# A change to a kernel

A Trainium2 kernel in raw Bass. Each change is traced through the code before it is run; then its result is given, and at the end why.

## The inputs

From the reference program:

~~~python
kernel_name = 'mk_decoder_postln_d4_seqx_r8_f91a09'
~~~

The reference program's inputs, by name, type and shape:

~~~text
x: float32 [16, 128, 256]
ctx_2048: float32 [16, 128, 256]
mask_BxS2_bk0: bool [16, 128]
L0_attn_Wq: float32 [256, 256]
L0_attn_Wk: float32 [256, 256]
L0_attn_Wv: float32 [256, 256]
L0_attn_Wo: float32 [256, 256]
L0_ffn_router_w: float32 [256, 16]
L0_ffn_router_b: float32 [16]
L0_ffn_expert_w: float32 [256, 256]
L0_ffn_expert_b: float32 [256]
L1_attn_w_qkvz: float32 [6144, 256]
L1_attn_w_ba: float32 [32, 256]
L1_attn_conv_w: float32 [4096, 4]
L1_attn_dt_bias: float32 [16]
L1_attn_A_log: float32 [16]
L1_attn_norm_weight: float32 [128]
L1_attn_w_out: float32 [256, 2048]
L1_xattn_time_decay: float32 [256]
L1_xattn_time_first: float32 [256]
L1_ffn_gate_w: float32 [16, 256]
L1_ffn_w_gate: float32 [16, 256, 176]
L1_ffn_w_up: float32 [16, 256, 176]
L1_ffn_w_down: float32 [16, 176, 256]
L1_ffn_sw_gate: float32 [256, 352]
L1_ffn_sw_up: float32 [256, 352]
L1_ffn_sw_down: float32 [352, 256]
L2_attn_wq: float32 [2048, 256]
L2_attn_wk: float32 [512, 256]
L2_attn_wv: float32 [512, 256]
L2_attn_wo: float32 [256, 2048]
L2_xattn_W_qkv: float32 [768, 256]
L2_xattn_W_o: float32 [256, 256]
L2_xattn_beta_q: float32 []
L2_xattn_beta_k: float32 []
L2_xattn_gate: float32 []
L2_xattn_log_tau: float32 []
L2_ffn_w_gate_up: float32 [1408, 256]
L2_ffn_w_down: float32 [256, 704]
L3_attn_w_qkv: float32 [256, 768]
L3_attn_b_qkv: float32 [768]
L3_attn_w_out: float32 [256, 256]
L3_attn_b_out: float32 [256]
L3_xattn_Wh: float32 [2, 128, 128]
L3_xattn_wg_w: float32 [256, 256]
L3_xattn_wo_w: float32 [256, 256]
L3_xattn_gn_gamma: float32 [256]
L3_xattn_gn_beta: float32 [256]
L3_ffn_w1: float32 [1024, 256]
L3_ffn_w2: float32 [256, 1024]
~~~

## The kernel

This version passes the check below. Parts that the changes do not touch are left out, as marked.

~~~python
from contextlib import ExitStack
import numpy as np
import concourse.bass as bass
from concourse import mybir
F32 = mybir.dt.float32
BF16 = mybir.dt.bfloat16
U32 = mybir.dt.uint32
I32 = mybir.dt.int32
U8 = mybir.dt.uint8
ALU = mybir.AluOpType
ACT = mybir.ActivationFunctionType
AX = mybir.AxisListType
B, S, D = 16, 128, 256
# ... lines 14 to 17 left out
class Shared:
    def __init__(self, nc, ctx, dram):
# ... lines 20 to 27 left out
        self.ident = sb("ident", [128, 128])
# ... lines 29 to 35 left out
        self.ps = ctx.enter_context(nc.psum_tensor("banks", [128, 8, 512], F32))
# ... lines 37 to 59 left out
def pe_turn_x(pe, g, ready, turned, turned_out, first=0, stop=None):
    nc = g.nc
    for n in range(first, stop or TURNS) if g.turn_next else ():
# ... lines 63 to 66 left out
        for t in range(GROUP):
            mm = nc.tensor.transpose(g.ps[:, n % 2, t * 128:(t + 1) * 128],
                                     g.x[:, t0 + t, c * 128:(c + 1) * 128], g.ident[:])
# ... lines 70 to 100 left out
def load_shared(nc, g, wait_context):
    with Layer(nc, "load") as L:
# ... lines 103 to 106 left out
        def _(sp):
            sp.dma_start(g.x[:], g.dram["x"].rearrange("b s d -> s b d")).then_inc(x_loaded, 16)
            sp.dma_start(g.ident[:], g.dram["ident"]).then_inc(x_loaded, 16)
# ... lines 110 to 117 left out
        def _(v):
            v.wait_ge(x_loaded, 32)
            nc.vector.tensor_copy(g.identb[:], g.ident[:]).then_inc(ready, B)
# ... lines 121 to 134 left out
HEADS, HD = 16, 16
# ... lines 136 to 144 left out
def narrow_attention(nc, g, name, rotary):
    HALF_HEADS = HEADS // 2
    with Layer(nc, name) as L:
# ... lines 148 to 166 left out
        probs = L.sb("probs", [128, HEADS, 128])
        probsT = L.sb("probsT", [128, HEADS, 128])
        rowmax = L.sb("rowmax", [128, HEADS])
        s = L.sem_set("loaded const mask_made biased staged proj qk_out rope_products roped packed "
                      "packed_out vals_moved scores maxed shifted exped probs_turned probs_out pv summed normed "
# ... lines 172 to 175 left out
        def half_banks(h):
            return by_head(ps[:, 2 * h:2 * h + 2, :])
        def heads(t, h):
            return t[:, h * HALF_HEADS:(h + 1) * HALF_HEADS, :]
# ... lines 180 to 204 left out
        def _(act):
# ... lines 206 to 218 left out
            def step(i, first, last):
# ... lines 220 to 223 left out
                for h in range(2):
                    act.wait_ge(s["shifted"], i * 2 + (h + 1))
                    A(heads(probs, h), heads(shifted, h), ACT.Exp, scale=HD ** -0.5 if rotary else 1.0).then_inc(s["exped"], 1)
                for h in range(2):
                    act.wait_ge(s["probs_turned"], i * 2 + (h + 1))
                    A(heads(probsT, h), half_banks(h), ACT.Copy).then_inc(s["probs_out"], 1)
# ... lines 230 to 239 left out
        def _(v):
# ... lines 241 to 260 left out
            def normalise(i):
                v.wait_ge(s["pv"], i + 1)
                V.reciprocal(rsum[:], psO[:, :, HD]).then_inc(s["summed"], 1)
                v.wait_ge(s["summed"], i + 1)
                V.tensor_tensor(o[:], psO[:, :, 0:HD], bc(rsum[:], 2, HD), ALU.mult).then_inc(s["normed"], 1)
            def add(i):
                v.wait_ge(s["out"], i + 1)
                V.tensor_tensor(g.x[:, i, :], ps[:, 7, D:2 * D], g.x[:, i, :], ALU.add).then_inc(s["added"], 1)
# ... lines 269 to 272 left out
            def shift(i, h):
                sc, sh = half_banks(h), heads(shifted, h)
                mx = rowmax[:, h * HALF_HEADS:(h + 1) * HALF_HEADS]
                at = i * 2 + (h + 1)
                v.wait_ge(s["scores"], at)
                if not rotary:
                    V.tensor_tensor(sh, sc, bc(maskf[:, 1, :], 1, HALF_HEADS), ALU.mult).then_inc(s["kept"], 1)
                    v.wait_ge(s["kept"], i * 4 + (2 * h + 1))
                    V.tensor_tensor(sh, sh, bc(maskf[:, 0, :], 1, HALF_HEADS), ALU.add).then_inc(s["kept"], 1)
# ... lines 282 to 286 left out
            def step(i, first, last):
                shift(i, 0)
                if not first:
                    normalise(i - 1)
# ... lines 291 to 303 left out
            normalise(B - 1)
# ... lines 305 to 308 left out
        def _(pe):
            mm_, turn = nc.tensor.matmul, nc.tensor.transpose
# ... lines 311 to 316 left out
            def pack(i):
                pe.wait_ge(s["roped"], i + 1)
                for n in range(8):
                    mm = turn(ps[:, 4 + n // 4, n % 4 * 128:(n % 4 + 1) * 128],
                              rot[:, 4 * n:4 * n + 4, :].rearrange("p h e -> p (h e)"), g.ident[:])
                mm.then_inc(s["packed"], 1)
            def turn_output(i):
                pe.wait_ge(s["normed"], i + 1)
                of = o[:].rearrange("p h e -> p (h e)")
                for c in range(DC):
                    mm = turn(ps[:, 7, c * 128:(c + 1) * 128], of[:, c * 128:(c + 1) * 128], g.ident[:])
# ... lines 328 to 340 left out
            def turn_probs(i, h):
                pe.wait_ge(s["exped"], i * 2 + (h + 1))
                for k in range(HALF_HEADS):
                    mm = turn(half_banks(h)[:, k, :], heads(probs, h)[:, k, :], g.ident[:])
                mm.then_inc(s["probs_turned"], 1)
            def values(i, h):
                pe.wait_ge(s["vals_moved"], i + 1)
                pe.wait_ge(s["probs_out"], i * 2 + (h + 1))
                for k in range(h * HALF_HEADS, (h + 1) * HALF_HEADS):
# ... lines 350 to 352 left out
            def step(i, first, last):
# ... lines 354 to 359 left out
                turn_probs(i, 0)
                if not last:
                    pack(i + 1)
                turn_probs(i, 1)
# ... lines 364 to 377 left out
def layer0_cross(nc, g):
    with Layer(nc, "l0x") as L:
# ... lines 380 to 383 left out
        probs = L.sb("probs", [128, B, 128])
# ... lines 385 to 388 left out
        s = L.sem_set("loaded scores chain exped probs_turned probs_out read added "
# ... lines 390 to 397 left out
        def _(pe):
# ... lines 399 to 405 left out
            for i in range(B):
                mm = nc.tensor.transpose(ps[:, 2 + i // 4, i % 4 * 128:(i % 4 + 1) * 128], probs[:, i, :], g.ident[:])
                if i % 4 == 3:
                    mm.then_inc(s["probs_turned"], 1)
# ... lines 410 to 420 left out
        def _(v):
# ... lines 422 to 436 left out
            nc.vector.tensor_reduce(rsum[:], probs[:], AX.X, ALU.add).then_inc(s["chain"], 1)
# ... lines 438 to 450 left out
        def _(act):
            act.wait_ge(s["chain"], 7)
            nc.scalar.activation(probs[:], sc[:], ACT.Exp, scale=D ** -0.5).then_inc(s["exped"], 1)
            for n in range(4):
                act.wait_ge(s["probs_turned"], n + 1)
# ... lines 456 to 461 left out
def layer0_ffn(nc, g):
    with Layer(nc, "l0f") as L:
# ... lines 464 to 486 left out
        def _(pe):
# ... lines 488 to 494 left out
            for i in range(B):
                mm = nc.tensor.transpose(ps[0:ROUTED, 4 + i // 4, i % 4 * 128:(i % 4 + 1) * 128], lg[:, i, :], g.ident[:])
# ... lines 497 to 559 left out
KH, VH = 8, 16
# ... lines 561 to 567 left out
def layer1_delta(nc, g):
    with Layer(nc, "l1a") as L:
# ... lines 570 to 602 left out
        s = L.sem_set(
# ... lines 604 to 607 left out
            "z_proj z_out u_made u_out r_made vr_made w_made w_out o_made gated gsq gsum g_ln g_rs normed "
# ... lines 609 to 623 left out
        def heads(t, half):
            return t[:, half * HALF:(half + 1) * HALF, :]
# ... lines 626 to 712 left out
        def _(pool):
# ... lines 714 to 732 left out
            for i in range(ROUNDS):
                for h in range(2):
# ... lines 735 to 737 left out
                    P.tensor_tensor(heads(al, h), heads(aT, h), bc(outer[:], 1, HALF), ALU.mult).then_inc(s["al_made"], 1)
# ... lines 739 to 743 left out
        def _(pe):
# ... lines 745 to 757 left out
            def turn_values(h):
                for k in range(HALF):
                    slot = HALF * h + k
                    mm = nc.tensor.transpose(slots(h)[:, k, :], conv[:, 2 + slot % 2, slot // 2 * S:(slot // 2 + 1) * S], g.ident[:])
# ... lines 762 to 771 left out
            def turn_output(h):
                for k in range(HALF):
                    mm = nc.tensor.transpose(slots(h)[:, k, :], go[:, HALF * h + k, :], g.ident[:])
# ... lines 775 to 829 left out
            def round_(i):
# ... lines 831 to 852 left out
                if i:
                    for h in range(2):
                        pe.wait_ge(s["normed"], 2 * i - 1 + h)
# ... lines 856 to 933 left out
            for h in range(2):
                mm = nc.tensor.transpose(ps[:, 5, h * 128:(h + 1) * 128], in_rounds[:, h * 128:(h + 1) * 128], g.ident[:])
# ... lines 936 to 942 left out
            for h in range(2):
                pe.wait_ge(s["normed"], 2 * ROUNDS - 1 + h)
# ... lines 945 to 951 left out
        def _(act):
# ... lines 953 to 970 left out
            def decay_exp(i, h):
                act.wait_ge(s["scanned"], 2 * i + h + 1)
                A(heads(e, h), heads(e, h), ACT.Exp).then_inc(s["decay_exp"], 1)
# ... lines 974 to 981 left out
            def square(i, h):
                act.wait_ge(s["gated"], 2 * i + h + 1)
                A(heads(oT, h), heads(go, h), ACT.Square).then_inc(s["gsq"], 1)
# ... lines 985 to 989 left out
            def output_turned(i, h):
                act.wait_ge(s["o_turned"], 2 * i + h + 1)
                A(heads(oT, h), slots(h), ACT.Copy).then_inc(s["oT_out"], 1)
            def z_out(i, h):
                act.wait_ge(s["z_proj"], 2 * i + h + 1)
                A(heads(z, h), slots(h), ACT.Silu).then_inc(s["z_out"], 1)
            def round_(i):
# ... lines 997 to 999 left out
                for h in range(2):
                    act.wait_ge(s["v_turned"], 2 * i + h + 1)
                    A(heads(vt, h), slots(h), ACT.Copy).then_inc(s["v_out"], 1)
# ... lines 1003 to 1080 left out
        def _(v):
# ... lines 1082 to 1128 left out
            def normalise(i, u):
                v.wait_ge(s["norm_in"], 16 * i + 16)
                V.scalar_tensor_tensor(conv[:, u, :], conv[:, u, :], (1.0, 128 ** -0.5)[u], sq[:, u, :], ALU.mult,
                                       ALU.mult).then_inc(s["kq_normed"], 1)
            def weigh(i, h):
                k, b0 = i // 2, batch0(i) + 4 * h
                t = heads(e, h).rearrange("p (b r) n -> p b r n", r=2)
                v.wait_ge(s["decay_exp"], 2 * i + h + 1)
                V.tensor_tensor(t, t, bc(beta[:, b0:b0 + 4, 2 * k:2 * k + 2], 3, 128), ALU.mult).then_inc(s["e_made"], 1)
            def scan(i, h):
# ... lines 1139 to 1142 left out
                V.tensor_tensor_scan(heads(e, h).rearrange("p k n -> p (k n)"), rows[:, h * 1024:(h + 1) * 1024], floor, 0.0,
                                     ALU.add, ALU.max).then_inc(s["scanned"], 1)
            def take_products(i, h, t, w):
                pr = unit(2 + h).rearrange("p (b w n) -> p b w n", w=2, n=S)[:, :, w, :]
                return V.tensor_tensor(heads(t, h).rearrange("p (b r) n -> p b r n", r=2), bc(pr, 2, 2),
                                       heads(e, h).rearrange("p (b r) n -> p b r n", r=2), ALU.mult)
# ... lines 1149 to 1202 left out
            def gate(i, h):
                v.wait_ge(s["o_made"], 2 * i + h + 1)
                v.wait_ge(s["z_out"], 2 * i + h + 1)
                V.tensor_tensor(heads(go, h), slots(2 + h), heads(z, h), ALU.mult).then_inc(s["gated"], 1)
            def sum_gated(i, h):
                v.wait_ge(s["gsq"], 2 * i + h + 1)
                V.tensor_reduce(ss[:, HALF * h:HALF * h + HALF], heads(oT, h), AX.X, ALU.add).then_inc(s["gsum"], 1)
            def scale_gated(i, h):
                v.wait_ge(s["g_rs"], i + 1)
                V.tensor_tensor(heads(go, h), heads(go, h), bc(rs[:, HALF * h:HALF * h + HALF], 2, 128), ALU.mult).then_inc(s["normed"], 1)
# ... lines 1213 to 1215 left out
                V.tensor_tensor(t, unit(h).rearrange("p (b n) -> p b n", n=D), t, ALU.add).then_inc(s["added"], 1)
# ... lines 1217 to 1219 left out
            def round_(i):
                more = i + 1 < ROUNDS
                for u in range(2):
                    normalise(i, u)
# ... lines 1224 to 1298 left out
def layer1_wkv(nc, g):
    with Layer(nc, "l1x") as L:
# ... lines 1301 to 1324 left out
        def _(pe):
            for n in range(DC * QUADS):
# ... lines 1327 to 1329 left out
                for j in range(GROUP):
                    t = n % QUADS * GROUP + j
                    mm = nc.tensor.transpose(ps[:, 2 + n % QUADS, j * 128:(j + 1) * 128],
                                             y[:, t * 128:(t + 1) * 128], g.ident[:])
# ... lines 1334 to 1394 left out
                V.tensor_tensor(x4, x4, ps[:, 2 + n % QUADS, :].rearrange("p (t e) -> p t e", t=GROUP), ALU.add).then_inc(s["added"], 1)
# ... lines 1396 to 1400 left out
def layer1_moe(nc, g):
    with Layer(nc, "l1f") as L:
# ... lines 1403 to 1409 left out
        earlier = L.sb("earlier", [128, 128])
# ... lines 1411 to 1418 left out
        before = L.sb("before", [128, B, EXPERTS])
# ... lines 1420 to 1480 left out
        def _(pe):
# ... lines 1482 to 1501 left out
            def shared_out(t):
                pe.wait_ge(s["sh_mid"], t + 1)
                for k, n in enumerate(WIDTHS):
                    mm = nc.tensor.transpose(ps[0:n, 4 + t % 2, k * 128:(k + 1) * 128], mid[:, t % 2, k * 128:k * 128 + n], g.ident[:])
# ... lines 1506 to 1517 left out
            def turn_rows(e):
                if e >= 2:
                    pe.wait_ge(s["ex_turned_out"], e - 1)
                for c in range(DC):
                    mm = nc.tensor.transpose(ps[:, 6 + e % 2, c * 128:(c + 1) * 128], xe[:, e, c * 128:(c + 1) * 128], g.ident[:])
# ... lines 1523 to 1531 left out
            def turn_mid(e):
                pe.wait_ge(s["ex_mid"], e + 1)
                nc.tensor.transpose(ps[:, 2 + e % 2, 0:128], mid[:, e % 2, 0:128], g.ident[:])
                nc.tensor.transpose(ps[0:INNER - 128, 2 + e % 2, 128:256], mid[:, e % 2, 128:INNER], g.ident[:]).then_inc(s["ex_mid_turned"], 1)
# ... lines 1536 to 1676 left out
def layer2_attention(nc, g):
    with Layer(nc, "l2a") as L:
# ... lines 1679 to 1692 left out
        probs = L.sb("probs", [128, HEADS, 128])
        probsT = L.sb("probsT", [128, HEADS, 128])
        rowmax = L.sb("rowmax", [128, HEADS])
        s = L.sem_set("loaded w_loaded mask_made staged queries keys values q_out k_out v_out vals_moved scores maxed "
                      "shifted exped summed rs normed probs_turned probs_out pv o_out out added "
                      "ln_stats ln_mean ln_sqrt ln_out x_turned x_turned_out")
        ps = g.ps
        HALF_HEADS = HEADS // 2
        SHARE = HEADS // KV
        block = L.block()
        def half_banks(h):
            return by_head(ps[:, 2 * h:2 * h + 2, :])
        def next_banks(h):
            return by_head(ps[:, 4 + 2 * h:6 + 2 * h, :])
        def heads(t, h):
            return t[:, h * HALF_HEADS:(h + 1) * HALF_HEADS, :]
        def tiles(engine, step):
            step(0, True, False)
            with engine.Fori(1, B - 1) as i:
                step(i, False, False)
            step(B - 1, False, True)
        @block.sync
        def _(sp):
            d = g.dram
            sp.dma_start(wk[:], d["l2a_wk"].rearrange("(c p) (h n) -> p c h n", p=128, h=KV)).then_inc(s["loaded"], 16)
            sp.dma_start(wv[:], d["l2a_wv"].rearrange("(c p) n -> p c n", p=128)).then_inc(s["loaded"], 16)
            sp.dma_start(maskf[:], d["window"]).then_inc(s["loaded"], 16)
            sp.dma_start(wq[:], d["l2a_wq"].rearrange("(c p) (h n) -> p c h n", p=128, h=HEADS)).then_inc(s["w_loaded"], 16)
            sp.dma_start(wo[:], d["l2a_wo"].rearrange("(h p) n -> p h n", p=128)).then_inc(s["w_loaded"], 16)
        @block.scalar
        def _(act):
            A = nc.scalar.activation
            def stage(i):
                A(xi[:], g.xT[:, :, bass.ts(i, 128)], ACT.Copy).then_inc(s["staged"], 1)
            def kv_out(i):
                act.wait_ge(s["keys"], i + 1)
                A(kT[:], ps[:, 4, :].rearrange("p (h n) -> p h n", h=KV), ACT.Copy).then_inc(s["k_out"], 1)
                if not (isinstance(i, int) and i == 0):
                    act.wait_ge(s["vals_moved"], i)
                act.wait_ge(s["values"], i + 1)
                A(ready[:], ps[:, 5, :].rearrange("p (h n) -> p h n", h=KV), ACT.Copy).then_inc(s["v_out"], 1)
            def queries_out(i, h):
                act.wait_ge(s["queries"], i * 2 + (h + 1))
                A(heads(qT, h), next_banks(h), ACT.Copy).then_inc(s["q_out"], 1)
            def exps(i, h):
                act.wait_ge(s["shifted"], i * 2 + (h + 1))
                A(heads(probs, h), heads(shifted, h), ACT.Exp, scale=128 ** -0.5).then_inc(s["exped"], 1)
            def step(i, first, last):
                if not last:
                    stage(i + 1)
                exps(i, 0)
                exps(i, 1)
                if not last:
                    kv_out(i + 1)
                for h in range(2):
                    act.wait_ge(s["probs_turned"], i * 2 + (h + 1))
                    A(heads(probsT, h), half_banks(h), ACT.Copy).then_inc(s["probs_out"], 1)
                    if not last:
                        queries_out(i + 1, h)
                for h in range(2):
                    act.wait_ge(s["pv"], i * 2 + (h + 1))
                    A(heads(oT, h), half_banks(h), ACT.Copy).then_inc(s["o_out"], 1)
            stage(0)
            kv_out(0)
            for h in range(2):
                queries_out(0, h)
            tiles(act, step)
            act_norm(act, g, s["ln_mean"], s["ln_sqrt"])
            act_turn_x(act, g, s["x_turned"], s["x_turned_out"])
        @block.vector
        def _(v):
            V = nc.vector
            def shift(i, h):
                mx = rowmax[:, h * HALF_HEADS:(h + 1) * HALF_HEADS]
                v.wait_ge(s["scores"], i * 2 + (h + 1))
                V.tensor_reduce(mx, half_banks(h), AX.X, ALU.max).then_inc(s["maxed"], 1)
                v.wait_ge(s["maxed"], i * 2 + (h + 1))
                V.tensor_tensor(heads(shifted, h), half_banks(h), bc(mx, 2, 128), ALU.subtract).then_inc(s["shifted"], 1)
            def normalise(i, h):
                rs = rsum[:, h * HALF_HEADS:(h + 1) * HALF_HEADS]
                v.wait_ge(s["exped"], i * 2 + (h + 1))
                V.tensor_reduce(rs, heads(probs, h), AX.X, ALU.add).then_inc(s["summed"], 1)
                v.wait_ge(s["summed"], i * 2 + (h + 1))
                V.tensor_scalar(rs, rs, 1e-9, None, ALU.max).then_inc(s["rs"], 1)
                v.wait_ge(s["rs"], i * 4 + (2 * h + 1))
                V.reciprocal(rs, rs).then_inc(s["rs"], 1)
                v.wait_ge(s["rs"], i * 4 + (2 * h + 2))
                V.tensor_tensor(heads(probs, h), heads(probs, h), bc(rs, 2, 128), ALU.mult).then_inc(s["normed"], 1)
            def add(i):
                v.wait_ge(s["out"], i + 1)
                V.tensor_tensor(g.x[:, i, :], ps[:, 6, 0:D], g.x[:, i, :], ALU.add).then_inc(s["added"], 1)
                dve_stats(v, g, i, (s["added"], i + 1), s["ln_stats"])
            def step(i, first, last):
                if not first:
                    v.wait_ge(s["pv"], i * 2)
                v.wait_ge(s["v_out"], i + 1)
# ... lines 1789 to 1798 stand in the diff
            add(B - 1)
            v.wait_ge(s["added"], B)
            dve_norm(v, g, s["ln_stats"], s["ln_mean"], s["ln_sqrt"], s["ln_out"], have_stats=True)
        @block.tensor
        def _(pe):
            mm_, turn = nc.tensor.matmul, nc.tensor.transpose
            def project_kv(i):
                for h in range(KV):
                    for c in range(DC):
                        mm = mm_(ps[:, 4, h * 128:(h + 1) * 128], wk[:, c, h, :], g.xT[:, c, bass.ts(i, 128)], start=c == 0, stop=c == 1)
                mm.then_inc(s["keys"], 1)
                pe.wait_ge(s["staged"], i + 1)
                for c in range(DC):
                    mm = mm_(ps[:, 5, :], xi[:, c, :], wv[:, c, :], start=c == 0, stop=c == 1)
                mm.then_inc(s["values"], 1)
            def project_q(i, h):
                for k in range(HALF_HEADS):
                    for c in range(DC):
                        mm = mm_(next_banks(h)[:, k, :], wq[:, c, h * HALF_HEADS + k, :], g.xT[:, c, bass.ts(i, 128)], start=c == 0, stop=c == 1)
                mm.then_inc(s["queries"], 1)
            def scores(i, h):
                pe.wait_ge(s["k_out"], i + 1)
                pe.wait_ge(s["q_out"], i * 2 + (h + 1))
                for q in (2 * h, 2 * h + 1):
                    mm_(ps[:, q, :], g.identb[:], maskb[:].rearrange("p h n -> p (h n)"), start=True, stop=False)
# ... lines 1824 to 1829 stand in the diff
                    mm = mm_(ps[:, 6, 0:D], oT[:, h, :], wo[:, h, :], start=h == 0, stop=h == HEADS - 1)
                mm.then_inc(s["out"], 1)
            def step(i, first, last):
                if not last:
                    pe.wait_ge(s["q_out"], i * 2 + 2)
                    project_kv(i + 1)
                for h in range(2):
                    if not first:
                        pe.wait_ge(s["o_out"], i * 2 + (h - 1))
                    scores(i, h)
                if not first:
                    output(i - 1)
                if not last:
# ... lines 1843 to 1857 stand in the diff
                    for k in range(h * HALF_HEADS, (h + 1) * HALF_HEADS):
                        mm = mm_(half_banks(h)[:, k % HALF_HEADS, :], vals[:, k // SHARE, :], probsT[:, k, :], start=True, stop=True)
                    mm.then_inc(s["pv"], 1)
            pe.wait_ge(s["loaded"], 48)
            pe.wait_ge(s["mask_made"], 1)
            project_kv(0)
            pe.wait_ge(s["k_out"], 1)
            pe.wait_ge(s["v_out"], 1)
            pe.wait_ge(s["w_loaded"], 32)
            for h in range(2):
                project_q(0, h)
            tiles(pe, step)
            output(B - 1)
            pe_turn_x(pe, g, s["ln_out"], s["x_turned"], s["x_turned_out"])
CLIP = 54
def layer2_cross(nc, g):
    with Layer(nc, "l2x") as L:
        wq = L.sb("wq", [128, DC, D])
        wo = L.sb("wo", [128, DC, D])
        knobs = L.sb("knobs", [128, 4])
        ex = L.sb("ex", [128, 4])
        coef = L.sb("coef", [128, 1])
        qT = L.sb("qT", [128, DC, TOK])
        sc = L.sb("sc", [128, B, 128])
        work = [L.sb(f"work{n}", [128, B, 128]) for n in range(2)]
        best = L.sb("best", [128, B, 8])
        probs = L.sb("probs", [128, B, 128])
        probsT = L.sb("probsT", [128, B, 128])
        rowmax = L.sb("rowmax", [128, B])
        rsum = L.sb("rsum", [128, B])
        oT = L.sb("oT", [128, B, DC, 128])
        s = L.sem_set("loaded queries q_out scores chain kept exped knobs_exp probs_turned probs_out read "
                      "o_out out added ln_stats ln_mean ln_sqrt ln_out x_turned x_turned_out")
        ps = g.ps
        four = ps[:, 2:6, :].rearrange("p a (b n) -> p (a b) n", b=4)
        block = L.block()
        @block.sync
        def _(sp):
            d = g.dram
            sp.dma_start(wq[:], d["l2x_wq"].rearrange("(c p) n -> p c n", p=128)).then_inc(s["loaded"], 16)
            sp.dma_start(wo[:], d["l2x_wo"].rearrange("(c p) n -> p c n", p=128)).then_inc(s["loaded"], 16)
            sp.dma_start(knobs[:], d["l2x_knobs"].broadcast_to([128, 4])).then_inc(s["loaded"], 16)
        @block.tensor
        def _(pe):
            pe.wait_ge(s["loaded"], 48)
            for n in range(DC * 4):
                m, t = n % DC, n // DC
                if n >= 2:
                    pe.wait_ge(s["q_out"], n - 1)
                for c in range(DC):
                    mm = nc.tensor.matmul(ps[:, n % 2, :], wq[:, c, m * 128:(m + 1) * 128], g.xT[:, c, t * 512:(t + 1) * 512],
                                          start=c == 0, stop=c == 1)
                mm.then_inc(s["queries"], 1)
            pe.wait_ge(s["q_out"], DC * 4)
            for i in range(B):
                for c in range(DC):
                    mm = nc.tensor.matmul(ps[:, 2 + i // 4, i % 4 * 128:(i % 4 + 1) * 128], qT[:, c, i * 128:(i + 1) * 128],
                                          g.memT[:, c, i * 128:(i + 1) * 128], start=c == 0, stop=c == 1)
            mm.then_inc(s["scores"], 1)
            pe.wait_ge(s["kept"], 1)
            for i in range(B):
                mm = nc.tensor.transpose(ps[:, 2 + i // 4, i % 4 * 128:(i % 4 + 1) * 128], probs[:, i, :], g.ident[:])
            mm.then_inc(s["probs_turned"], 1)
            pe.wait_ge(s["probs_out"], 1)
            for i in range(B):
                if i % 2 == 0 and i >= 4:
                    pe.wait_ge(s["o_out"], i // 2 - 1)
                for c in range(DC):
                    mm = nc.tensor.matmul(ps[:, i // 2 % 2, (i % 2 * 2 + c) * 128:(i % 2 * 2 + c + 1) * 128],
                                          g.mem[:, i, c * 128:(c + 1) * 128], probsT[:, i, :], start=True, stop=True)
                if i % 2:
                    mm.then_inc(s["read"], 1)
            for i in range(B):
                if i % 2 == 0:
                    pe.wait_ge(s["o_out"], i // 2 + 1)
                    if i >= 8:
                        pe.wait_ge(s["added"], i - 6)
                for c in range(DC):
                    mm = nc.tensor.matmul(ps[:, 2 + i // 2 % 4, i % 2 * D:(i % 2 + 1) * D], oT[:, i, c, :], wo[:, c, :],
                                          start=c == 0, stop=c == 1)
                mm.then_inc(s["out"], 1)
            pe_turn_x(pe, g, s["ln_out"], s["x_turned"], s["x_turned_out"])
        @block.scalar
        def _(act):
            act.wait_ge(s["loaded"], 48)
            nc.scalar.activation(ex[:, 2:3], knobs[:, 2:3], ACT.Exp, scale=-1.0).then_inc(s["knobs_exp"], 1)
            nc.scalar.activation(ex[:, 3:4], knobs[:, 3:4], ACT.Exp).then_inc(s["knobs_exp"], 1)
            for n in range(DC * 4):
                m, t = n % DC, n // DC
                act.wait_ge(s["queries"], n + 1)
                nc.scalar.activation(qT[:, m, t * 512:(t + 1) * 512], ps[:, n % 2, :], ACT.Copy).then_inc(s["q_out"], 1)
            act.wait_ge(s["chain"], 8)
            nc.scalar.activation(probs[:], sc[:], ACT.Exp).then_inc(s["exped"], 1)
            act.wait_ge(s["probs_turned"], 1)
            nc.scalar.activation(probsT[:], four, ACT.Copy).then_inc(s["probs_out"], 1)
# ... lines 1953 to 1958 left out
        def _(v):
# ... lines 1960 to 1990 left out
            V.tensor_tensor(probs[:], probs[:], keep[:], ALU.mult).then_inc(s["kept"], 1)
            v.wait_ge(s["kept"], 1)
            link(V.tensor_reduce(rsum[:], probs[:], AX.X, ALU.add))
# ... lines 1994 to 2006 left out
def quantised_ffn(nc, g, name, inner, halves):
# ... lines 2008 to 2012 left out
    with Layer(nc, name) as L:
# ... lines 2014 to 2079 left out
                    P.tensor_tensor(g.x[:, bass.ds(j * PAIR + t, 1), :], g.x[:, bass.ds(j * PAIR + t, 1), :], back[t][:].unsqueeze(1), ALU.add).then_inc(s["added"], 1)
# ... lines 2081 to 2156 left out
        def _(v):
# ... lines 2158 to 2180 left out
            V.tensor_tensor(diag[:, 0:C1, :], bc(g.ident[:], 1, C1), bc(sc1[:], 2, 128), ALU.mult)
            V.tensor_tensor(diag[:, C1:, :], bc(g.ident[:], 1, DC), bc(sc2[:], 2, 128), ALU.mult).then_inc(s["diag_made"], 1)
# ... lines 2183 to 2222 left out
def layer3_retention(nc, g):
    with Layer(nc, "l3x") as L:
# ... lines 2225 to 2252 left out
        def _(pe):
# ... lines 2254 to 2287 left out
            for n in range(B // 2):
# ... lines 2289 to 2291 left out
                for t in range(2):
                    for c in range(DC):
                        mm = nc.tensor.transpose(ps[:, n % 2, (t * 2 + c) * 128:(t * 2 + c + 1) * 128],
                                                 o[:, 2 * n + t, c * 128:(c + 1) * 128], g.ident[:])
# ... lines 2296 to 2364 left out
                V.tensor_tensor(g.x[:, i, :], ps[:, 2 + i // 2 % 2, i % 2 * D:(i % 2 + 1) * D], g.x[:, i, :], ALU.add).then_inc(s["added"], 1)
# ... lines 2366 to 2385 left out
def shape_constants():
# ... lines 2387 to 2389 left out
    c = {
        "ident": np.eye(128, dtype=np.float32),
# ... lines 2392 to 2405 left out
def layouts(a):
# ... lines 2407 to 2426 left out
    heads = a["L1_attn_w_qkvz"].reshape(KH, 6, 128, D)
    w = heads[:, [1, 0, 2, 3, 4, 5]].reshape(KH, 768, DC, 128).transpose(0, 3, 2, 1)
# ... lines 2429 to 2456 left out
~~~

## The check

Each version is built for the chip and then run in the instruction-level simulator with its race detector on. The run must end, and the outputs must be finite and agree with the reference within bounds. A version can fail by a data race, a semaphore race, a deadlock, NaN or inf, wrong values, a read of memory that it has not written, or a refusal by the build. The simulator fills memory that was never written with NaN and refuses most reads of bytes that still belong to an earlier tile. The race detector takes semaphore waits and drains, with what follows from them, as order. Queue order serves between TensorE's matmuls and transposes, except in the row-tile case below; on another engine it does not order a compute instruction's write after an earlier compute instruction's read, whatever the distance. It also counts as data races, when nothing orders them, two engines on one PSUM bank and 32-partition quadrant, reads included; two matmuls from different row tiles of one tiling mode into one bank and quadrant; and two Pool instructions in which different Q7 cores both read or both write the same 16 partitions, the cores being counted from each operand's start partition. A wait on an engine's compute instruction covers its earlier compute instructions. Most reads of SBUF or PSUM bytes last written under another tensor's name are refused, padding included.

## Change 1, to the kernel above

~~~diff
--- before.py
+++ after.py
@@ -1789,10 +1789,10 @@
                 V.tensor_copy(vals[:], ready[:]).then_inc(s["vals_moved"], 1)
                 for h in range(2):
                     shift(i, h)
+                for h in range(2):
+                    normalise(i, h)
                 if not first:
                     add(i - 1)
-                for h in range(2):
-                    normalise(i, h)
             v.wait_ge(s["loaded"], 48)
             V.tensor_copy(maskb[:], bc(maskf[:], 1, 4)).then_inc(s["mask_made"], 1)
             tiles(v, step)
@@ -1824,6 +1824,11 @@
                     for k in range(4):
                         mm = mm_(ps[:, q, k * 128:(k + 1) * 128], qT[:, 4 * q + k, :], kT[:, (4 * q + k) // SHARE, :], start=False, stop=k == 3)
                 mm.then_inc(s["scores"], 1)
+            def turn_probs(i, h):
+                pe.wait_ge(s["normed"], i * 2 + (h + 1))
+                for k in range(HALF_HEADS):
+                    mm = turn(half_banks(h)[:, k, :], heads(probs, h)[:, k, :], g.ident[:])
+                mm.then_inc(s["probs_turned"], 1)
             def output(i):
                 pe.wait_ge(s["o_out"], i * 2 + 2)
                 for h in range(HEADS):
@@ -1843,15 +1848,12 @@
                     pe.wait_ge(s["k_out"], i + 2)
                     pe.wait_ge(s["v_out"], i + 2)
                     project_q(i + 1, 0)
-                for h in range(2):
-                    pe.wait_ge(s["normed"], i * 2 + (h + 1))
-                    for k in range(HALF_HEADS):
-                        mm = turn(half_banks(h)[:, k, :], heads(probs, h)[:, k, :], g.ident[:])
-                    mm.then_inc(s["probs_turned"], 1)
+                turn_probs(i, 0)
                 if not last:
                     if not first:
                         pe.wait_ge(s["added"], i)
                     project_q(i + 1, 1)
+                turn_probs(i, 1)
                 for h in range(2):
                     pe.wait_ge(s["vals_moved"], i + 1)
                     pe.wait_ge(s["probs_out"], i * 2 + (h + 1))
~~~

### Trace

1. Hunks in order.
 - Vector `step`: `normalise(i, 0..1)` moves ahead of `add(i - 1)`. Touched, `dve_stats` apart: `probs`, `rsum`, `g.x`, PSUM bank 6 columns 0:D, and semaphores `exped`, `summed`, `rs`, `normed`, `out`, `added`.
 - PE helper: `turn_probs(i, h)` is added. It waits on `normed`, writes `half_banks(h)` (banks 0-1 or 2-3) and increments `probs_turned`.
 - PE `step`: the loop of two turns is split, with `project_q(i + 1, 1)` (banks 6, 7) and its `added` wait placed between them.

2. Can the split turns overwrite banks still being read? `turn_probs(i, 0)` writes banks 0-1 after `normed >= 2i+1`. The vector reads of both score halves, in `shift(i, 0)` and `shift(i, 1)`, precede every normalise on that engine, so this wait covers them. `turn_probs(i, 1)` waits for 2i+2, and banks 2-3 are covered likewise. While ACT copies banks 0-1 out, PE writes 6-7 and then 2-3, which are disjoint banks.

3. Semaphore values. `probs_turned` goes to 2i+1 and then 2i+2, as ACT expects. `queries` goes to 2i+3 and 2i+4 for `i + 1`, in unchanged order. `rs` runs 4i+1 to 4i+4 in the order h=0, h=1. `added` reaches i after `add(i - 1)`. Each semaphore still has one producing engine here.

4. Is there a wait cycle? Take i=1.
 - PE runs `project_kv(2)`, the scores and `output(0)`, which brings `out` to 1. It then runs `project_q(2, 0)`, waits `normed >= 3` and turns half 0, waits `added >= 1`, runs `project_q(2, 1)`, waits `normed >= 4` and turns half 1.
 - Vector runs both shifts, then both normalises, which need only `exped` 3 and 4. It then runs `add(0)`, which needs `out >= 1`, already issued earlier by PE.
 - ACT runs both exps after `shifted` 3 and 4, then `kv_out(2)`, which needs `keys`, `values` and `vals_moved >= 2`. All of these come from the start of the step.
 - ACT then alternates: `probs_turned` 3, `queries` 5, `probs_turned` 4, `queries` 6. PE supplies 3 after `queries` 5, then `queries` 6, then 4. No supplier waits on a later ACT step, so the chain advances.

5. First trip, i=0: no add, no output and no `added` wait. `project_q(1, 1)` writes banks 6-7 after `queries_out(0, 1)`, because `q_out >= 2` was waited at the top of the step. This is ordered.

6. Is bank 6 safe now that `add(i - 1)` comes after normalise? In a middle trip such as i=7, `output(6)` fills `ps[:, 6, 0:D]`, and vector `add(6)` reads it and takes `added` to 7. PE executes `pe.wait_ge(s["added"], i)` with 7 before `project_q(8, 1)` writes bank 6. The later `output(7)` in trip 8 stands behind that wait too. Middle trips are therefore closed up to i=14.

7. Last trip, i=15 (B=16). PE runs `output(14)` into bank 6, giving `out` 15. The block `if not last:` holding the `added` wait is skipped. PE then turns both halves on `normed` 31 and 32, runs values on `vals_moved >= 16` and `probs_out` 31 and 32, and leaves the loop. Then `output(B - 1)` runs with the single wait `pe.wait_ge(s["o_out"], i * 2 + 2)`, which is 32, and writes `ps[:, 6, 0:D]`.

8. On the vector side of that trip, the order is shifts, `normalise(15, 0)`, `normalise(15, 1)` (`normed` 32), then `add(14)`, which reads bank 6 as `ps[:, 6, 0:D]`. What would order this read before the write of `output(15)`? `o_out` 32 comes from ACT after `pv` 32. `pv` 32 comes from PE after `probs_out` 32, then `probs_turned` 32, then `normed` 32. That increment belongs to an instruction before `add(14)`. `vals_moved` 16 is earlier still. No link in this chain includes `added >= 15`.
 In the former order `add(14)` preceded `normalise(15, ...)`, so `normed` 32 covered its read. Now nothing does.

9. Both accesses use bank 6 on all 128 partitions. The Trainium skill on PSUM says TensorE writing while VectorE reads one bank and quadrant is a collision, so this is a bank conflict as well as a write after an unordered read. If PE got ahead, the sums would also be wrong. Likely timing lets the add finish first, since turns, copies and values lie between, yet that is not an order.

10. Remaining places. `probs` is rewritten by `exps(i + 1)` only after ACT waited `probs_turned` 2i+2. `add(15)` waits `out` 16. `g.x[:, i, :]` stays on the vector engine in these lines.

11. Weighing: no cycle and no bad operand was found. One unordered pair appears on every schedule, in the last trip: `add(14)` reading bank 6 against `output(15)` writing it. The forecast is that the race detector reports a data race there.

Verdict before the run: it fails with a data race (chance of passing: 5 in 100).

### Result

The version failed with a data race.

~~~text
PsumBankConflict: PSUM bank conflict (core 0): PE WRITE(banks) and the earlier DVE READ(banks) both use PSUM bank 6, partitions 0-31, and nothing orders them: the earlier instruction is DVE instruction #2039 and engine PE is only synchronized with DVE instructions through #2038.
Prior Instruction I-13977 : DVE TensorTensor wait:S[l2a_out]>=15 out=[dt.float32@x_tok_set+3584:[[4096, 128], [1, 256]]] in=[dt.float32@banks_set+3072:[[4096, 128], [1, 256]], dt.float32@x_tok_set+3584:[[4096, 128], [1, 256]]] op=AluOpType.add  update:S[l2a_added]++1
Current Instruction I-14443 :  PE Matmult wait:S[l2a_o_out]>=32 out=[dt.float32@banks_set+3072:[[4096, 128], [1, 256]]] in=[dt.float32@l2a_wo_set:[[4096, 128], [1, 256]], dt.float32@l2a_oT_set:[[2048, 128], [1, 128]]] start_tensor_calc=True stop_tensor_calc=False tile_size=(128, 128) tile_position=(0, 0) 
~~~

## Trying a fix

Step 8 found this fault: DVE #2039, waiting `l2a_out` >= 15, is `add(14)`; the PE Matmult waiting `l2a_o_out` >= 32 is `output(15)`. Synchronization stops at #2038, before the bank 6 read. The tail needs `added` >= 15, because the last trip skips `step`'s wait.

~~~diff
--- before.py
+++ after.py
@@ -1870,4 +1870,5 @@
                 project_q(0, h)
             tiles(pe, step)
+            pe.wait_ge(s["added"], B - 1)
             output(B - 1)
             pe_turn_x(pe, g, s["ln_out"], s["x_turned"], s["x_turned_out"])
~~~

`added` reaches 15 only with `add(14)`, so its bank 6 read precedes `output(15)`. The wait cannot block: `add(14)` needs `out` 15, already supplied by `output(14)`. The increment to 16 belongs to `add(15)`, which needs `out` 16 and so follows the new wait. Middle trips keep their own `added` wait, and the moved normalises keep theirs. The remaining risk is a second fault hidden behind the reported one; it looks small. Chance of passing: 95 in 100.

The patched version passed the check.

The run confirms that the wait closes the reported pair and that no further fault shows in the check; the patched version was not run on a chip. The patch cures the fault and keeps the whole change. It gives up only the freedom of `output(15)` to start before `add(14)` ends, which was the fault itself. The try's count supposes that `dve_stats`, whose body is left out, does not increment `added`; if it did, 15 would be reached before `add(14)`, so the pass bears the count out. Middle trips keep their own `added` wait, so the printed lines show no other place to mend.

## Why change 1 failed

The deciding rule is in the text of the check: a wait on an engine's compute instruction covers its earlier compute instructions, and so none that come later. In the passing kernel `add(i - 1)` stood before the normalises, so in the last trip the wait on `normed` covered its read of bank 6 without naming it.

The Trainium skill on PSUM says the chip does not arbitrate a TensorE write against a VectorE read in one bank and quadrant, so the hazard is real there.

The trace in hindsight. Steps 7 and 8 decided it: the wait skipped in the last trip, and the chain that ends ahead of the add. Step 6's count holds: the wait in trip 14 asks for 14, which orders the read by `add(13)` before `project_q(15, 1)` and `output(14)`, but not the read by `add(14)` before `output(15)`. The patched version's pass agrees with step 4's finding of no cycle for this order. Step 9's remark that likely timing lets the add finish first was not tested. No second fault was named.

To carry over. When an access is moved after the increment that used to cover it, follow the waits of the next conflicting access on another engine in every trip, a peeled last trip included, where a guard under `if not last:` is absent.
